# A change to a kernel

A Trainium2 kernel in raw Bass. Each change is traced through the code before it is run; then its result is given, and at the end why.

## The inputs

From the reference program:

~~~python
kernel_name = 'mk_conv_attn_hybrid_d2_conv_nchw512_r2_37b21f'
~~~

The reference program's inputs, by name, type and shape:

~~~text
x: float32 [16, 256, 32, 32]
L0_conv_Wq: float32 [32, 256]
L0_conv_bq: float32 [32]
L0_conv_Wk: float32 [32, 256]
L0_conv_bk: float32 [32]
L0_conv_Wv: float32 [32, 256]
L0_conv_bv: float32 [32]
L0_conv_Wo: float32 [256, 32]
L0_conv_bo: float32 [256]
L0_conv_gamma: float32 [1]
L1_attn_K1_w: float32 [256, 256]
L1_attn_K1_b: float32 [256]
L1_attn_Q1_w: float32 [256, 256]
L1_attn_K2_w: float32 [256, 256]
L1_attn_K2_b: float32 [256]
L1_attn_Q2_w: float32 [256, 256]
L1_attn_V_w: float32 [256, 256]
L1_attn_lambda_q1: float32 [8, 1]
L1_attn_lambda_k1: float32 [8, 1]
L1_attn_lambda_q2: float32 [8, 1]
L1_attn_lambda_k2: float32 [8, 1]
L1_attn_gn_w: float32 [256]
L1_attn_gn_b: float32 [256]
L1_attn_out_w: float32 [256, 256]
L1_attn_out_b: float32 [256]
L1_ffn_router: float32 [256, 8]
L1_ffn_shared_gate: float32 [256, 128]
L1_ffn_shared_up: float32 [256, 128]
L1_ffn_shared_down: float32 [128, 256]
L1_ffn_W_gate: float32 [8, 256, 128]
L1_ffn_W_up: float32 [8, 256, 128]
L1_ffn_W_down: float32 [8, 128, 256]
~~~

## The kernel

This version passes the check below. Parts that the changes do not touch are left out, as marked.

~~~python
from contextlib import ExitStack
import numpy as np
import concourse.bass as bass
from concourse import mybir
F32 = mybir.dt.float32
F32R = mybir.dt.float32r
ACT = mybir.ActivationFunctionType
ALU = mybir.AluOpType
AX = mybir.AxisListType
P = 128
B, C, N = 16, 256, 1024
CT = C // P
NT = N // P
HALF = 512
NH = N // HALF
CR = 32
NR = N // P
HEADS, HD = 8, 32
UNITS = 2 * HEADS
SCALE = float(HD) ** -0.5
E, HID = 8, 128
NE = E + 1
CQ = 256
AUX = 96
KS = AUX + 2
NST, NP, NS = 3, 4, 2
PAIRS = NT // 2
GROUPS = 3
def sum_groups(u):
    return ((0, 1, 2), (3, 4, 5), (6, 7)) if u < UNITS - 1 else ((0, 1, 2), (3, 4, 5))
def alone(u):
    return () if u < UNITS - 1 else (6, 7)
ADDED = [u * NT + kt for u in range(UNITS) for group in sum_groups(u) for kt in group[1:]]
LN_EPS = 1e-5
W_QK = 0
W_V = W_QK + 4 * CT * C
W_O = W_V + CT * C
W_R = W_O + CT * C
W_GU = W_R + CT * E
W_DOWN = W_GU + NE * 2 * CT * HID
W_SEL = W_DOWN + NE * C
W_SPLIT = W_SEL + E
F_QKV = 0
F_WO = F_QKV + CT * 3 * CR
F_ID = F_WO + C
F_BLK = F_ID + P
F_IDX = F_BLK + P
F_VEC = F_IDX + NT * E
(V_BVK, V_BO, V_GAM, V_K1B, V_K2B, V_GNW, V_GNB, V_OUTB, V_LAM) = (
    0, 1, 3, 4, 6, 8, 10, 12, 14)
F_ALL = F_VEC + V_LAM + 32
def adds(tile):
    u, kt = divmod(tile, NT)
    upto = max([kt] + [group[1] for group in sum_groups(u) if kt == group[0]])
    return sum(at <= u * NT + upto for at in ADDED)
def ones_after(u, pair):
    late = {2: (u, 0), 0: (u - 1, 1), 1: (u - 1, 2)}.get(pair)
    return [late] if late and late[0] >= 0 else []
AHEAD = NT + 4
PROJ_BESIDE = ((5, 1), (5, 2), (5, 3), (6, 0))
def back_bank(i, k):
    return (0, 1, 4, 5)[k] if i else (k + 2) % 4
def ring_order():
    before = [("proj", t) for t in range(4)] + [("score", 0, q) for q in range(NT)] + [("turn", 0)]
    before += [("score", *divmod(n, NT)) for n in range(NT, AHEAD)]
    beside = {}
# ... lines 67 to 76 left out
BEFORE, BESIDE = ring_order()
RING = BEFORE + [item for place in sorted(BESIDE) for item in BESIDE[place]]
RING_AT = {item: n for n, item in enumerate(RING)}
SLOT_USES = [len(range(s, UNITS, NST)) for s in range(NST)]
STACK_DMAS, AUX_DMAS = 5, 2
DVE_STEPS = 148
RECIP_AT, HEAD_AT = (4, 5), 6
RECIPS = len(RECIP_AT)
FIRST_STEPS = 14
NORM_AT = (UNITS - 1, 0)
def build(nc, x, w_split, w_full, out):
    ctx = ExitStack()
    with ctx:
        def sb(name, shape, dt=F32):
            return ctx.enter_context(nc.sbuf_tensor(name, shape, dt))
        def sem(name):
            return ctx.enter_context(nc.semaphore(name))
        wh = sb("w_hi", [P, W_SPLIT], F32R)
        wl = sb("w_lo", [P, W_SEL], F32R)
        wf = sb("w_full", [P, F_ALL])
        ones = sb("ones", [P, CR])
        gbo = sb("gamma_bo", [P, CT])
        nlam = sb("minus_lambda", [P, HEADS])
        xin = sb("x_tile", [P, CT, N])
        res = sb("residual", [P, CT, N])
        xh = sb("act_hi", [P, CT, N], F32R)
        xl = sb("act_lo", [P, CT, N], F32R)
        stage = sb("stage", [P, 2, 4, N])
        stack = sb("stack", [P, NST, 2, N], F32R)
        probs = sb("probs", [P, NP, N])
        psums = sb("prob_sums", [P, NS, N])
        vt = sb("v_tokens", [P, NT, C])
        ocm = xin
        oh = sb("o_head", [P, 2, CQ])
        rec = sb("recip_sum", [P, CQ])
        comb_t = stack[:, NST - 1, 0, :]
        nm = sb("minus_max", [P, 2, NT])
        mrow = sb("max_rows", [NT, 2, P], F32R)
        small = sb("small", [P, 160])
        route = sb("route", [P, 6, NT * E])
        ot = route[:, 0:4, :].rearrange("p a n -> p (a n)")
        flat = stage[:, :, :, :].rearrange("p a t n -> p (a t n)")
        xt = flat[:, 0:NT * C].rearrange("p (t c) -> p t c", t=NT)
        vkq_sb = flat[0:3 * CR, 4096:4096 + N]
        vk_sb = vkq_sb[0:2 * CR, :]
        qt_sb = flat[:, 5120:5120 + NR * CR].rearrange("p (r c) -> p r c", r=NR)
        kt_sb = flat[:, 5376:5376 + NR * CR].rearrange("p (r c) -> p r c", r=NR)
        a2_sb = flat[0:CR, 5632:5632 + C]
        at_sb = flat[0:CR, 5888:5888 + 5 * CR].rearrange("p (a c) -> p a c", a=5)
        on_sb = flat[:, 0:CT * N].rearrange("p (t n) -> p t n", t=CT)
        raw_rest = probs[:, :, :].rearrange("p s n -> p (s n)")[:, 0:W_SPLIT - W_DOWN]
        th = flat[:, 0:2 * HALF].rearrange("p (s n) -> p s n", s=2)
        hid = flat[:, 1024:1024 + 2 * HALF].rearrange("p (s n) -> p s n", s=2)
        hh, hl = (stack[:, slot, 0, :].rearrange("p (s n) -> p s n", s=2) for slot in range(2))
        gu = flat[:, 2048:2048 + HALF]
        guu = flat[:, 2560:2560 + HALF]
        lrow = flat[:, 3072:3072 + N]
        last_out = flat[:, 3072:3072 + CT * HALF].rearrange("p (t n) -> p t n", t=CT)
        ps = ctx.enter_context(nc.psum_tensor("psum", [P, 8, HALF], F32))
        def wide(slot):
            return ps[:, 2 - 2 * slot:4 - 2 * slot, :]
        def ident():
            return wf[:, F_ID:F_ID + P]
        def vec(c, n=1, rows=P):
            return wf[0:rows, F_VEC + c:F_VEC + c + n]
        def conv_small(c):
            return small[0:CR, 32 + c:33 + c]
        raw_in, full_in, setup = sem("raw_weights_in"), sem("full_weights_in"), sem("setup_done")
        setup_step = sem("setup_step")
        filled = sem("constants_filled")
        x_in, x_used, res_saved = sem("x_in"), sem("x_used"), sem("residual_saved")
        y_out = [sem(f"y_out{half}") for half in range(NH)]
        step = sem("dve_step")
        q_full, q_ready, vk_full, vk_ready = sem("conv_q_filled"), sem("conv_q_ready"), sem("conv_vk_filled"), sem("conv_vk_ready")
        kt_in, a_full, a_max, a_exp = sem("conv_keys_in"), sem("conv_scores_filled"), sem("conv_max"), sem("conv_exp")
        a_rec, a_ready, a2_full, a2_ready = sem("conv_recip"), sem("conv_probs_ready"), sem("conv_wo_filled"), sem("conv_wo_ready")
        c_full = sem("conv_filled")
        t_full, t_var, t_sd, t_rs = sem("tokens_filled"), sem("ln_var"), sem("ln_sd"), sem("ln_rstd")
        n_act, n_dve = sem("ln_normed_act"), sem("ln_normed_dve")
# ... lines 156 to 161 left out
        st_full, p_ready, pv_done = sem("st_filled"), sem("probs_ready"), sem("pv_done")
        sum_pool, ones_done = sem("sum_by_pool"), sem("ones_done")
        o_free, oh_ready = sem("o_free"), sem("o_head_ready")
        o_in = [sem(f"o_in{s}") for s in range(2)]
        g_stat, g_full, g_var, g_sd, g_coef = sem("gn_stat"), sem("gn_filled"), sem("gn_var"), sem("gn_sd"), sem("gn_coefficients")
        on_ready, on_hi, on_lo = sem("on_ready"), sem("on_hi"), sem("on_lo")
        y1_full, y1_ready = sem("y1_filled"), sem("y1_ready")
        r_full, r_rows, r_z, r_exp, r_comb = sem("router_filled"), sem("router_rows"), sem("router_z"), sem("router_exp"), sem("combine_ready")
        cb_full, cb_hi, cb_lo = sem("combine_filled"), sem("combine_hi"), sem("combine_lo")
        f_full, f_th, f_hid, f_hi, f_lo, f_down, f_out = (
            sem("ffn_filled"), sem("ffn_tanh"), sem("ffn_hidden"), sem("ffn_hidden_hi"), sem("ffn_hidden_lo"), sem("ffn_down"), sem("ffn_out"))
        block = ctx.enter_context(nc.Block())
        @block.sync
        def _(sp):
            sp.dma_start(wf[:, :], w_full).then_inc(full_in, 16)
            sp.dma_start(flat[:, 0:W_DOWN], w_split[:, 0:W_DOWN]).then_inc(raw_in, 16)
            sp.dma_start(raw_rest, w_split[:, W_DOWN:W_SPLIT]).then_inc(raw_in, 16)
            sp.dma_start(xin[:, :, :], x[0].rearrange("(t p) n -> p t n", p=P)).then_inc(x_in, 16)
            def load_keys(n):
                sp.wait_ge(vk_ready, n * NH + NH)
                sp.dma_start(kt_sb.rearrange("p r c -> p (r c)"), vk_sb[CR:2 * CR, :]
                             .rearrange("p (a n) -> p a n", a=4)).then_inc(kt_in, 16)
            load_keys(0)
            def batch(b, following):
                def load_stack(u):
                    s, rows, m = u % NST, slice(HD * (u // 2 % 4), HD * (u // 2 % 4) + HD), u % 2
                    st = stack[:, s, :, :].bitcast(F32)
                    q_parts = ((st[HD:2 * HD, 0, :], stage[rows, 1, 2 * m, :]),
                               (st[2 * HD:3 * HD, 0, :], stage[rows, 0, 2 * m, :]))
                    k_parts = ((st[0:HD, :, :], stage[rows, 0, 2 * m:2 * m + 2, :]),
                               (st[HD:2 * HD, 1, :], stage[rows, 0, 2 * m + 1, :]),
                               (st[2 * HD:3 * HD, 1, :], stage[rows, 1, 2 * m + 1, :]))
                    for t, parts in ((2 * m, q_parts), (2 * m + 1, k_parts)):
                        if u < 2:
                            sp.wait_ge(ring_free, b * len(RING) + RING_AT["proj", t] + 1)
                        elif u >= NST and t == 2 * m:
                            sp.wait_ge(st_full, b * 2 * UNITS * NT + (u - NST + 1) * 2 * NT)
                        for dst, src in parts:
                            sp.dma_start(dst, src).then_inc(stack_in[s], 16)
                def load_aux(u):
                    sp.wait_ge(ring_free, b * len(RING) + RING_AT["turn", u] + 1)
                    for part in range(2):
                        sp.dma_start(stack[AUX + part:AUX + part + 1, u % NST, 0, :].bitcast(F32)
                                     .rearrange("p (t n) -> p t n", t=NT),
                                     mrow[:, part, :].bitcast(F32)).then_inc(aux_in[u % NST], 16)
                def save_head(h):
                    sp.wait_ge(oh_ready, b * HEADS + h + 1)
                    for c in range(4):
                        sp.dma_start(ocm[HD * (h % 4):HD * (h % 4) + HD, h // 4, c * CQ:(c + 1) * CQ],
                                     oh[HD * c:HD * c + HD, h % 2, :]).then_inc(o_in[h % 2], 16)
                for u in range(NST):
                    load_stack(u)
                load_aux(0)
                for u in range(UNITS):
                    if u and u - 1 + NST < UNITS:
                        load_stack(u - 1 + NST)
                    if u + 1 < UNITS:
                        load_aux(u + 1)
                    if u % 2 and u >= 3:
                        save_head((u - 3) // 2)
                save_head(HEADS - 1)
                sp.wait_ge(on_lo, b * NH * CT + NH * CT)
                sp.dma_start(xin[:, :, :], x[following].rearrange("(t p) n -> p t n", p=P)).then_inc(x_in, 16)
                load_keys(b + 1)
                for half in range(NH):
                    sp.wait_ge(f_out, b * NH * CT + CT + CT * (half + 1))
                    cols = slice(half * HALF, (half + 1) * HALF)
                    sp.dma_start(out[b].rearrange("(t p) n -> p t n", p=P)[:, :, cols],
                                 last_out if half else res[:, :, cols]).then_inc(y_out[half], 16)
            with sp.Fori(0, B - 1) as b:
                batch(b, b + 1)
            batch(B - 1, B - 1)
            sp.wait_ge(y_out[0], B * 16)
            sp.wait_ge(y_out[1], (B + 1) * 16)
        @block.gpsimd
        def _(pool):
            nc.gpsimd.memset(ones[:, :], 1.0).then_inc(filled, 1)
            pool.wait_ge(filled, 1)
            nc.gpsimd.memset(stack[AUX:P, :, :, :].bitcast(F32), 1.0).then_inc(filled, 1)
            with pool.Fori(0, B) as b:
                def add_head(h):
                    pool.wait_ge(o_free, b * UNITS + 2 * h + 2)
                    nc.gpsimd.tensor_tensor(oh[:, h % 2, :], oh[:, h % 2, :], ot[:, :],
                                            ALU.add).then_inc(oh_ready, 1)
                for u in range(UNITS):
                    for g, group in enumerate(sum_groups(u)):
                        n = u * GROUPS + g
                        total = psums[:, n % NS, :]
                        for kt in group[1:]:
                            k = u * NT + kt
                            pool.wait_ge(p_ready, b * 2 * UNITS * NT + 2 * k + 2)
                            if kt == group[1] and n >= NS:
                                pool.wait_ge(ones_done, b * UNITS * GROUPS + n - NS + 1)
                            if kt > group[1]:
                                pool.wait_ge(sum_pool, b * len(ADDED) + adds(k) - 1)
                            first = probs[:, (k - 1) % NP, :] if kt == group[1] else total
                            nc.gpsimd.tensor_tensor(total, first, probs[:, k % NP, :], ALU.add).then_inc(sum_pool, 1)
                        if g == 0 and u % 2 and u >= 3:
                            add_head((u - 3) // 2)
        @block.scalar
        def _(act):
            act.wait_ge(raw_in, 32)
            nc.scalar.activation(wh[:, 0:W_DOWN], flat[:, 0:W_DOWN], ACT.Copy).then_inc(setup, 1)
            nc.scalar.activation(wh[:, W_DOWN:W_SPLIT], raw_rest, ACT.Copy).then_inc(setup, 1)
            act.wait_ge(full_in, 16)
            act.wait_ge(setup_step, 2)
            nc.scalar.activation(small[:, 16:32], small[:, 0:16], ACT.Exp).then_inc(setup_step, 1)
            def conv_vk(n, half):
                act.wait_ge(vk_full, n * NH + half + 1)
                nc.scalar.activation(vkq_sb[:, half * HALF:(half + 1) * HALF], ps[0:3 * CR, 2 + half, :],
                                     ACT.Identity, bias=vec(V_BVK, rows=3 * CR)).then_inc(vk_ready, 1)
            def conv_exp(n):
                act.wait_ge(a_max, n + 1)
                nc.scalar.activation(at_sb[:, 0, :], ps[0:CR, 7, C:C + CR], ACT.Exp, bias=conv_small(0),
                                     accum_out=conv_small(1)).then_inc(a_exp, 1)
            act.wait_ge(setup, 7)
            conv_vk(0, 0)
            conv_vk(0, 1)
            conv_exp(0)
            def normalise(n, i):
                act.wait_ge(t_var, n * 2 + i + 1)
                nc.scalar.activation(small[:, 64:72], small[:, 56:64], ACT.Sqrt).then_inc(t_sd, 1)
                act.wait_ge(t_rs, n * 2 + i + 1)
                for k in range(2):
                    for tt in (2 * k, 2 * k + 1):
                        last = nc.scalar.activation(
                            xt[:, tt, :], ps[:, 6 + k, (tt % 2) * C:(tt % 2 + 1) * C], ACT.Identity,
                            bias=small[:, 80 + tt:81 + tt], scale=small[:, 72 + tt:73 + tt])
                    last.then_inc(n_act, 1)
            normalise(0, 0)
            with act.Fori(0, B) as b:
                def layer_norm(i):
                    for k in range(4):
                        act.wait_ge(back_full, b * 8 + 4 * i + k + 1)
                        cols = slice((k // 2) * HALF, (k // 2 + 1) * HALF)
                        nc.scalar.activation(xh[:, k % 2, cols], ps[:, back_bank(i, k), :], ACT.Copy).then_inc(back_hi, 1)
                layer_norm(0)
                def project(n):
                    g, t = divmod(n, 4)
                    act.wait_ge(ring_full, b * len(RING) + RING_AT["proj", n] + 1)
                    dst = stage[:, 0, t, :].bitcast(F32R)
                    src = wide(RING_AT["proj", n] % 2).rearrange("p h n -> p (h n)")
                    if t % 2 == 0:
                        ins = nc.scalar.activation(dst, src, ACT.Copy, scale=SCALE)
                    else:
                        ins = nc.scalar.activation(dst, src, ACT.Identity,
                                                   bias=vec((V_K1B, V_K2B)[t // 2] + g))
                    ins.then_inc(proj_hi, 1)
                act.wait_ge(y_out[1], b * 16 + 16)
                for t in range(4):
                    project(t)
                for k in range(4):
                    act.wait_ge(v_full, b * 4 + k + 1)
                    nc.scalar.activation(vt[:, 2 * k:2 * k + 2, :],
                                         ps[:, 4 + k, :].rearrange("p (t c) -> p t c", t=2),
                                         ACT.Copy).then_inc(v_ready, 1)
                for u in range(UNITS):
                    for kt in range(NT):
                        k = u * NT + kt
                        if k >= NP:
                            act.wait_ge(pv_done, b * UNITS * NT + k - NP + 1)
                            if k == NP or adds(k - NP) > adds(k - NP - 1):
                                act.wait_ge(sum_pool, b * len(ADDED) + adds(k - NP))
                        for half in range(2):
                            act.wait_ge(st_full, b * 2 * UNITS * NT + 2 * k + half + 1)
                            nc.scalar.activation(probs[:, k % NP, half * HALF:(half + 1) * HALF],
                                                 ps[:, 4 + half, :], ACT.Exp).then_inc(p_ready, 1)
                        for item in BESIDE[u, kt // 2] if kt % 2 == 0 else []:
                            if item[0] == "proj":
                                if item[1] == 4:
                                    for s in range(NST):
                                        done = len(range(s, 8, NST))
                                        act.wait_ge(stack_in[s], (b * SLOT_USES[s] + done) * STACK_DMAS * 16)
                                project(item[1])
                def norm_coefficients(t):
                    act.wait_ge(g_var, b * CT + t + 1)
                    nc.scalar.activation(small[:, 104 + t:105 + t], small[:, 102 + t:103 + t], ACT.Sqrt,
                                         bias=small[:, 111:112]).then_inc(g_sd, 1)
                    act.wait_ge(g_coef, b * CT + t + 1)
                def norm_heads(t, half, dst):
                    return nc.scalar.activation(dst[:, t, half * HALF:(half + 1) * HALF], ocm[:, t, half * HALF:(half + 1) * HALF],
                                                ACT.Identity, scale=small[:, 106 + t:107 + t], bias=small[:, 108 + t:109 + t])
                norm_coefficients(0)
                for s in range(2):
                    act.wait_ge(o_in[s], (b * (HEADS // 2) + HEADS // 4) * 4 * 16)
                for half in range(NH):
                    norm_heads(0, half, on_sb)
                    norm_heads(0, half, xh).then_inc(on_hi, 1)
                norm_coefficients(1)
                for s in range(2):
                    act.wait_ge(o_in[s], (b + 1) * (HEADS // 2) * 4 * 16)
                for half in range(NH):
                    norm_heads(1, half, xh).then_inc(on_hi, 1)
                normalise(b, 1)
                layer_norm(1)
                for half in range(NH):
                    conv_vk(b + 1, half)
                act.wait_ge(r_z, b + 1)
                nc.scalar.activation(route[:, 1, :], route[:, 0, :], ACT.Exp).then_inc(r_exp, 1)
                def hidden_hi(i):
                    act.wait_ge(f_hid, b * NH * NE + i + 1)
                    if i >= 2:
                        act.wait_ge(f_down, b * NH * NE + i - 1)
                    nc.scalar.activation(hh[:, i % 2, :], hid[:, i % 2, :], ACT.Copy).then_inc(f_hi, 1)
                for i in range(NH * NE):
                    if i == 3:
                        nc.scalar.activation(last_out, res[:, :, HALF:N], ACT.Copy).then_inc(res_saved, 1)
                    if i == 1:
                        act.wait_ge(cb_full, b + 1)
                        nc.scalar.activation(comb_t[0:E, :], ps[0:E, 0:2, :].rearrange("p h n -> p (h n)"),
                                             ACT.Copy).then_inc(cb_hi, 1)
                    if i == NE + 1:
                        conv_exp(b + 1)
                    act.wait_ge(f_full, b * NH * NE + i + 1)
                    if i >= 2:
                        act.wait_ge(f_hid, b * NH * NE + i - 1)
                    nc.scalar.activation(th[:, i % 2, :], ps[:, 2 + 3 * (i % 2), :], ACT.Tanh,
                                         scale=0.5).then_inc(f_th, 1)
                    if i:
                        hidden_hi(i - 1)
                hidden_hi(NH * NE - 1)
                normalise(b + 1, 0)
        @block.vector
        def _(dve):
            v = nc.vector
            dve.wait_ge(full_in, 16)
            lam = wf[:, F_VEC + V_LAM:F_VEC + V_LAM + 32].rearrange("p (m a h) -> p m a h", m=2, a=2)
            for m in range(2):
                v.tensor_tensor(small[:, 8 * m:8 * m + 8], lam[:, m, 0, :], lam[:, m, 1, :],
                                ALU.mult).then_inc(setup_step, 1)
            v.tensor_scalar(gbo[:, :], vec(V_BO, 2), vec(V_GAM), None, ALU.mult).then_inc(setup, 1)
            dve.wait_ge(setup_step, 3)
            v.tensor_tensor(small[:, 40:48], small[:, 24:32], small[:, 16:24], ALU.subtract).then_inc(setup_step, 1)
            dve.wait_ge(setup_step, 4)
            v.tensor_scalar(nlam[:, :], small[:, 40:48], -0.2, None, ALU.add).then_inc(setup, 1)
            dve.wait_ge(setup, 4)
            v.tensor_tensor(wl[:, 0:W_DOWN], flat[:, 0:W_DOWN], wh[:, 0:W_DOWN], ALU.subtract).then_inc(setup, 1)
            v.tensor_tensor(wl[:, W_DOWN:W_SEL], raw_rest[:, 0:W_SEL - W_DOWN], wh[:, W_DOWN:W_SEL],
                            ALU.subtract).then_inc(setup, 1)
            dve.wait_ge(setup, 6)
            v.memset(small[:, 111:112], LN_EPS).then_inc(setup, 1)
            v.memset(small[:, 1:2], 0.0).then_inc(f_out, CT)
            v.memset(small[:, 0:1], 0.0).then_inc(y_out[1], 16)
            def conv_q(n):
                dve.wait_ge(q_full, n + 1)
                v.tensor_copy(qt_sb, ps[:, 7, 0:NR * CR].rearrange("p (r c) -> p r c", r=NR)).then_inc(q_ready, 1)
            def conv_max(n):
                dve.wait_ge(a_full, n + 1)
                v.tensor_reduce(conv_small(0), ps[0:CR, 7, C:C + CR], AX.X, ALU.max, negate=True).then_inc(a_max, 1)
            def conv_probs(n):
                dve.wait_ge(a_exp, n + 1)
                v.reciprocal(conv_small(2), conv_small(1)).then_inc(a_rec, 1)
                dve.wait_ge(a_rec, n + 1)
                v.tensor_scalar(at_sb[:, 1:5, :], at_sb[:, 0:1, :].broadcast_to([CR, 4, CR]), conv_small(2),
                                None, ALU.mult).then_inc(a_ready, 1)
            def conv_wo(n):
                dve.wait_ge(a2_full, n + 1)
                v.tensor_scalar(a2_sb, ps[0:CR, 7, 0:C], vec(V_GAM, rows=CR), None, ALU.mult).then_inc(a2_ready, 1)
            def residual(n, half):
                cols = slice(half * HALF, (half + 1) * HALF)
                for t in range(CT):
                    k = CT * half + t
                    dve.wait_ge(c_full, n * 4 + 1 + k)
                    v.scalar_tensor_tensor(res[:, t, cols], ps[:, 2 + k, :], gbo[:, t:t + 1], xin[:, t, cols],
                                           ALU.add, ALU.add).then_inc(x_used, 1)
            conv_q(0)
            conv_max(0)
            conv_probs(0)
            conv_wo(0)
            for half in range(NH):
                residual(0, half)
            taken = [0]
            def link_from(base, ins):
                taken[0] += 1
                ins.then_inc(step, 1)
                dve.wait_ge(step, base + taken[0])
            def statistics(n, i, base):
# ... lines 439 to 450 left out
                v.scalar_tensor_tensor(small[:, 88:96], small[:, 88:96], 0.25, small[:, 88:96],
                                       ALU.mult, ALU.mult).then_inc(step, 1)
                taken[0] += 1
                link_from(base, v.tensor_scalar(small[:, 48:56], small[:, 48:56], 1.0 / C, LN_EPS, ALU.mult, ALU.add))
                v.tensor_tensor(small[:, 56:64], small[:, 48:56], small[:, 88:96], ALU.add).then_inc(t_var, 1)
            def normalise(n, i, base):
                dve.wait_ge(t_sd, n * 2 + i + 1)
                link_from(base, v.reciprocal(small[:, 72:80], small[:, 64:72]))
                v.scalar_tensor_tensor(small[:, 80:88], small[:, 40:48], -0.5, small[:, 72:80],
                                       ALU.mult, ALU.mult).then_inc(t_rs, 1)
                dve.wait_ge(t_rs, n * 2 + i + 1)
                for k in range(2, 4):
                    for tt in (2 * k, 2 * k + 1):
                        last = v.tensor_scalar(xt[:, tt, :], ps[:, 2 + k, (tt % 2) * C:(tt % 2 + 1) * C],
                                               small[:, 72 + tt:73 + tt], small[:, 80 + tt:81 + tt],
                                               ALU.mult, ALU.add)
                    last.then_inc(n_dve, 1)
            statistics(0, 0, 0)
            normalise(0, 0, 0)
            assert taken[0] == FIRST_STEPS, taken[0]
            with dve.Fori(0, B) as b:
                taken[0] = 0
                base = b * DVE_STEPS + FIRST_STEPS
                def link(ins):
                    link_from(base, ins)
                def layer_norm(i):
                    for k in range(4):
                        cols = slice((k // 2) * HALF, (k // 2 + 1) * HALF)
                        dve.wait_ge(back_hi, b * 8 + 4 * i + k + 1)
                        v.tensor_tensor(xl[:, k % 2, cols], ps[:, back_bank(i, k), :], xh[:, k % 2, cols],
                                        ALU.subtract).then_inc(back_lo, 1)
                layer_norm(0)
                def ring_step(item):
# ... lines 484 to 494 left out
                    elif item[0] == "score":
                        _, u, q = item
                        v.tensor_reduce(nm[:, u % 2, q:q + 1], flat_in, AX.X, ALU.max,
                                        negate=True).then_inc(ring_free, 1)
                    else:
                        u = item[1]
# ... lines 501 to 507 left out
                def sum_recips(u, part):
                    if part == 0:
                        dve.wait_ge(ones_done, b * UNITS * GROUPS + (u + 1) * GROUPS)
                        if u:
                            dve.wait_ge(o_free, b * UNITS + u)
                    cols = slice(part * CQ // RECIPS, (part + 1) * CQ // RECIPS)
                    taken[0] += 1
                    v.reciprocal(rec[:, cols], ps[:, 6 + u % 2, CQ + cols.start:CQ + cols.stop]).then_inc(step, 1)
                def head_out(u):
                    h, bank = u // 2, 6 + u % 2
                    dve.wait_ge(step, base + taken[0])
                    if u % 2 == 0:
                        if h >= 2:
                            dve.wait_ge(o_in[h % 2], (b * (HEADS // 2) + h // 2) * 4 * 16)
                        v.tensor_tensor(oh[:, h % 2, :], ps[:, bank, 0:CQ], rec[:, :], ALU.mult).then_inc(o_free, 1)
                    else:
                        if h:
                            dve.wait_ge(oh_ready, b * HEADS + h)
                        v.scalar_tensor_tensor(ot[:, :], ps[:, bank, 0:CQ], nlam[:, h:h + 1], rec[:, :],
                                               ALU.mult, ALU.mult).then_inc(o_free, 1)
                def head_statistics(h):
                    dve.wait_ge(oh_ready, b * HEADS + h + 1)
                    v.bn_stats(small[:, 112 + 6 * h:118 + 6 * h], oh[:, h % 2, :]).then_inc(step, 1)
                    taken[0] += 1
                def norm_sums(t):
                    dve.wait_ge(step, base + taken[0])
                    means = small[:, 113 + 24 * t:135 + 24 * t:3]
                    v.tensor_copy(small[:, 0:8], means).then_inc(step, 1)
                    taken[0] += 1
                    link(v.tensor_tensor(small[:, 40:48], means, means, ALU.mult))
                    link(v.scalar_tensor_tensor(small[:, 8:16], small[:, 114 + 24 * t:136 + 24 * t:3], 2.0 / CQ, small[:, 40:48],
                                                ALU.mult, ALU.add))
                    v.tensor_reduce(small[:, 88 + 4 * t:92 + 4 * t], small[:, 0:16].rearrange("p (a n) -> p a n", n=4), AX.X,
                                    ALU.add).then_inc(g_stat, 1)
                def norm_variance(t):
                    dve.wait_ge(g_full, b * CT + t + 1)
                    groups = ps[:, 2 + 2 * t, 0:4].rearrange("p (a s) -> p a s", s=2)
                    for side in range(2):
                        rows = slice(64 * side, 64 * side + 64)
                        v.tensor_copy(small[rows, 96 + 2 * t:98 + 2 * t], groups[rows, :, side]).then_inc(step, 1)
                        taken[0] += 1
                    dve.wait_ge(step, base + taken[0])
                    mean, square = small[:, 96 + 2 * t:97 + 2 * t], small[:, 97 + 2 * t:98 + 2 * t]
                    v.scalar_tensor_tensor(small[:, 102 + t:103 + t], mean, mean, square, ALU.mult, ALU.subtract,
                                           reverse1=True).then_inc(g_var, 1)
                def norm_rest(t):
                    scale, mean = small[:, 106 + t:107 + t], small[:, 96 + 2 * t:97 + 2 * t]
                    dve.wait_ge(g_sd, b * CT + t + 1)
                    link(v.reciprocal(scale, small[:, 104 + t:105 + t]))
                    link(v.tensor_tensor(scale, scale, vec(V_GNW + t), ALU.mult))
                    v.scalar_tensor_tensor(small[:, 108 + t:109 + t], mean, scale, vec(V_GNB + t), ALU.mult, ALU.subtract,
                                           reverse1=True).then_inc(g_coef, 1)
                    dve.wait_ge(g_coef, b * CT + t + 1)
                def norm_low(t, half):
                    cols = slice(half * HALF, (half + 1) * HALF)
                    dve.wait_ge(on_hi, b * NH * CT + NH * t + half + 1)
                    v.tensor_tensor(xl[:, t, cols], on_sb[:, t, cols], xh[:, t, cols],
                                    ALU.subtract).then_inc(on_lo, 1)
                def beside_score(u, kt):
                    if u and kt in RECIP_AT:
                        sum_recips(u - 1, RECIP_AT.index(kt))
                    if u and kt == HEAD_AT:
                        head_out(u - 1)
                    if u % 2 and u >= 3 and kt == NT - 1:
                        head_statistics((u - 3) // 2)
# ... lines 573 to 602 left out
                for half in range(NH):
                    cols = slice(half * HALF, (half + 1) * HALF)
                    v.tensor_scalar(on_sb[:, 1, cols], ocm[:, 1, cols], small[:, 107:108],
                                    small[:, 109:110], ALU.mult, ALU.add).then_inc(on_ready, 1)
                    dve.wait_ge(on_ready, b * NH + half + 1)
                    norm_low(1, half)
# ... lines 609 to 616 left out
                def r3(i):
                    return route[:, i, :].rearrange("p (t e) -> p t e", t=NT)
                def wide8(col):
                    return small[:, col:col + NT].unsqueeze(2).broadcast_to([P, NT, E])
# ... lines 621 to 641 left out
                link(v.tensor_tensor(r3(2), r3(2), r3(3), ALU.add))
                v.tensor_tensor(r3(5), r3(2), r3(0), ALU.mult).then_inc(r_comb, 1)
                def hidden_lo(i):
                    dve.wait_ge(f_hi, b * NH * NE + i + 1)
                    v.tensor_tensor(hl[:, i % 2, :], hid[:, i % 2, :], hh[:, i % 2, :], ALU.subtract).then_inc(f_lo, 1)
                def sum_out(half):
                    dve.wait_ge(f_down, b * NH * NE + (half + 1) * NE)
                    for t in range(CT):
                        cols = slice(half * HALF, (half + 1) * HALF)
                        onto = last_out[:, t, :] if half else res[:, t, cols]
                        v.tensor_tensor(onto, ps[:, t, :], onto, ALU.add).then_inc(f_out, 1)
                for i in range(NH * NE):
# ... lines 654 to 667 left out
                    if i:
                        dve.wait_ge(f_hid, b * NH * NE + i)
                    link(v.scalar_tensor_tensor(gu, th[:, i % 2, :], 1.0, ps[:, bank, :], ALU.add, ALU.mult))
                    if i >= 2:
                        dve.wait_ge(f_lo, b * NH * NE + i - 1)
                    if e == 0:
                        v.scalar_tensor_tensor(hid[:, i % 2, :], gu, 0.5, ps[:, bank + 1, :],
                                               ALU.mult, ALU.mult).then_inc(f_hid, 1)
                    else:
                        link(v.tensor_tensor(guu, gu, ps[:, bank + 1, :], ALU.mult))
                        v.tensor_tensor(hid[:, i % 2, :], guu, ps[:, bank + 2, :], ALU.mult).then_inc(f_hid, 1)
                    if i:
                        hidden_lo(i - 1)
# ... lines 681 to 687 left out
                statistics(b + 1, 0, base)
                normalise(b + 1, 0, base)
                sum_out(1)
                assert taken[0] == DVE_STEPS, taken[0]
        @block.tensor
        def _(pe):
            mm = nc.tensor.matmul
            def split_mm(dst, w, wn, act_cols, first=True, last=True):
                n, ins = 0, None
                for kt in range(CT):
                    for wt, xx in ((wh, xh), (wl, xh), (wh, xl)):
                        ins = mm(dst, wt[:, w + kt * wn[0]:w + kt * wn[0] + wn[1]], xx[:, kt, act_cols],
                                 start=(first and n == 0), stop=(last and n == 3 * CT - 1))
                        n += 1
                return ins
            pe.wait_ge(full_in, 16)
            pe.wait_ge(setup, 6)
            pe.wait_ge(filled, 2)
            wqvk = wf[:, F_QKV:F_QKV + CT * 3 * CR].rearrange("p (t w) -> p t w", t=CT)
            def conv_q(n):
                rows = slice(2 * CR, 3 * CR)
                qr = vkq_sb[rows, :].rearrange("p (m r) -> p r m", r=NR)
                for r in range(NR):
                    last = nc.tensor.transpose(ps[:, 7, r * CR:(r + 1) * CR], qr[:, r, :],
                                               wf[rows, F_ID + 2 * CR:F_ID + 3 * CR])
                last.then_inc(q_full, 1)
            def conv_vk(n, half):
                if half == 0:
                    pe.wait_ge(x_in, n * 16 + 16)
                for kt in range(CT):
                    last = mm(ps[0:3 * CR, 2 + half, :], wqvk[:, kt, :],
                              xin[:, kt, half * HALF:(half + 1) * HALF], start=(kt == 0), stop=(kt == CT - 1))
                last.then_inc(vk_full, 1)
            def conv_scores(n):
                pe.wait_ge(q_ready, n + 1)
                pe.wait_ge(kt_in, n * 16 + 16)
                for r in range(NR):
                    last = mm(ps[0:CR, 7, C:C + CR], qt_sb[:, r, :], kt_sb[:, r, :], start=(r == 0), stop=(r == NR - 1))
                last.then_inc(a_full, 1)
            def conv_wo(n):
                pe.wait_ge(a_ready, n + 1)
                mm(ps[:, 7, 0:C], at_sb[:, 1:5, :].rearrange("p a c -> p (a c)"), wf[0:CR, F_WO:F_WO + C],
                   start=True, stop=True).then_inc(a2_full, 1)
            def conv_last(k):
                mm(ps[:, 2 + k, :], a2_sb[:, (k % 2) * P:(k % 2 + 1) * P],
                   vk_sb[0:CR, (k // 2) * HALF:(k // 2 + 1) * HALF], start=True, stop=True).then_inc(c_full, 1)
            for half in range(NH):
                conv_vk(0, half)
            pe.wait_ge(vk_ready, NH)
            conv_q(0)
            conv_scores(0)
            conv_wo(0)
            pe.wait_ge(a2_ready, 1)
            for k in range(4):
                conv_last(k)
            def tokens(n, i):
                for tt in range(NT):
                    if tt % 4 == 0:
                        pe.wait_ge((x_used, y1_ready)[i], n * 4 + tt // 2 + 2)
                    for ct in range(CT):
                        last = nc.tensor.transpose(ps[:, 4 + (tt // 2 + 2) % 4, (tt % 2) * C + ct * P:(tt % 2) * C + ct * P + P],
                                                   res[:, ct, tt * P:(tt + 1) * P], ident())
                    if tt % 2:
                        last.then_inc(t_full, 1)
            tokens(0, 0)
            with pe.Fori(0, B) as b:
# ... lines 754 to 809 left out
                def ones_mm(u, tile, last):
                    for c in range(4):
                        ins = mm(ps[HD * c:HD * c + HD, 6 + u % 2, CQ:2 * CQ], ones[:, :],
                                 tile[:, c * CQ:(c + 1) * CQ], start=False, stop=last, skip_group_check=True)
                    return ins
                def add_up(u, g):
                    pe.wait_ge(sum_pool, b * len(ADDED) + adds(u * NT + sum_groups(u)[g][-1]))
                    ones_mm(u, psums[:, (u * GROUPS + g) % NS, :], g == len(sum_groups(u)) - 1).then_inc(ones_done, 1)
                def norm_groups(t):
                    pe.wait_ge(g_stat, b * CT + t + 1)
                    mm(ps[:, 2 + 2 * t, 0:4], wf[:, F_BLK:F_BLK + P], small[:, 88 + 4 * t:92 + 4 * t],
                       start=True, stop=True).then_inc(g_full, 1)
                def values(tt):
                    n = 0
                    for kt in range(CT):
                        for xx, wt in ((xh, wh), (xh, wl), (xl, wh)):
                            last = mm(ps[:, 4 + tt // 2, (tt % 2) * C:(tt % 2 + 1) * C], xx[:, kt, tt * P:(tt + 1) * P],
                                      wt[:, W_V + kt * C:W_V + (kt + 1) * C], start=(n == 0), stop=(n == 5))
                            n += 1
                    if tt % 2:
                        last.then_inc(v_full, 1)
# ... lines 831 to 835 left out
                for u in range(UNITS):
                    s = u % NST
                    pe.wait_ge(aux_in[s], (b * SLOT_USES[s] + u // NST + 1) * AUX_DMAS * 16)
                    for pair in range(PAIRS):
                        for kt in (2 * pair, 2 * pair + 1):
                            k = u * NT + kt
                            for half in range(NH):
                                if k >= 1:
                                    pe.wait_ge(p_ready, b * 2 * UNITS * NT + 2 * k + half - 1)
                                mm(ps[:, 4 + half, :], stack[0:KS, s, 1, kt * P:(kt + 1) * P],
                                   stack[0:KS, s, 0, half * HALF:(half + 1) * HALF], start=True,
                                   stop=True).then_inc(st_full, 1)
                            if kt % 2 == 0:
                                for item in BESIDE[u, pair]:
# ... lines 850 to 881 left out
                def down(i):
                    half, e = divmod(i, NE)
                    pe.wait_ge(f_lo, b * NH * NE + i + 1)
                    if e == 0 and half:
                        pe.wait_ge(f_out, b * NH * CT + 2 * CT)
                    for t in range(CT):
                        col = W_DOWN + e * C + t * P
                        for n, (wt, hx) in enumerate(((wh, hh), (wl, hh), (wh, hl))):
                            last = mm(ps[:, t, :], wt[:, col:col + P], hx[:, i % 2, :],
                                      start=(e == 0 and n == 0), stop=(e == NE - 1 and n == 2))
                    last.then_inc(f_down, 1)
                for i in range(NH * NE):
                    half, e = divmod(i, NE)
                    cols = slice(half * HALF, (half + 1) * HALF)
                    if i == 0:
                        pe.wait_ge(vk_ready, b * NH + 2 * NH)
                    if i == NE + 1:
                        conv_scores(b + 1)
# ... lines 900 to 913 left out
                    if i == NE + 2:
                        pe.wait_ge(a2_ready, b + 2)
                    if e:
                        last = mm(ps[:, bank + 2, :], wh[:, W_SEL + e - 1:W_SEL + e].broadcast_to([P, P]), comb_t[:, cols],
                                  start=True, stop=True)
                    last.then_inc(f_full, 1)
                    if i == NE + 1:
# ... lines 921 to 932 left out
def kernel(**inputs):
    import concourse.bacc as bacc
    from concourse.bass_utils import run_bass_kernel_spmd
    a = {k: np.asarray(v) for k, v in inputs.items()}
    def by_rows(w):
        return w.reshape(CT, P, -1).transpose(1, 0, 2).reshape(P, -1)
    def spread(vec):
        return np.broadcast_to(vec.reshape(1, -1), (P, vec.size))
    def column(vec):
        return vec.reshape(-1, P).T
    def pad(w):
        return np.concatenate([w, np.zeros((P - w.shape[0], w.shape[1]), np.float32)])
    L0, L1, L2 = "L0_conv_", "L1_attn_", "L1_ffn_"
    parts = [by_rows(a[L1 + n].T) for n in ("Q1_w", "K1_w", "Q2_w", "K2_w", "V_w", "out_w")]
    parts.append(by_rows(a[L2 + "router"]))
    parts += [by_rows(a[L2 + "shared_gate"]), by_rows(a[L2 + "shared_up"])]
    for e in range(E):
        parts += [by_rows(a[L2 + "W_gate"][e]), by_rows(a[L2 + "W_up"][e])]
    parts += [a[L2 + "shared_down"]] + [a[L2 + "W_down"][e] for e in range(E)]
    sel = np.zeros((P, E), np.float32)
    for e in range(E):
        sel[e, e] = sel[32 + e, e] = 0.5
    parts.append(sel)
    w_split = np.ascontiguousarray(np.concatenate(parts, 1))
    qvk = np.concatenate([a[L0 + "Wv"].T, a[L0 + "Wk"].T, a[L0 + "Wq"].T], 1)
    blk = np.full((P, P), 1 / (4 * P), np.float32)
    idx = np.tile(E - np.arange(E, dtype=np.float32), (P, NT))
    full = [by_rows(qvk)]
    full += [pad(a[L0 + "Wo"].T), np.eye(P, dtype=np.float32), blk, idx]
    full += [pad(np.concatenate([a[L0 + n] for n in ("bv", "bk", "bq")])[:, None]), column(a[L0 + "bo"]),
             spread(a[L0 + "gamma"]), column(a[L1 + "K1_b"]), column(a[L1 + "K2_b"]), column(a[L1 + "gn_w"]),
             column(a[L1 + "gn_b"]), column(a[L1 + "out_b"])]
    full += [spread(a[L1 + "lambda_" + n]) for n in ("q1", "k1", "q2", "k2")]
    w_full = np.ascontiguousarray(np.concatenate(full, 1))
    arrays = {"x_dram": np.ascontiguousarray(a["x"].reshape(B, C, N)), "w_split_dram": w_split,
              "w_full_dram": w_full}
    nc = bacc.Bacc("TRN2", target_bir_lowering=False, num_devices=1)
    args = [nc.dram_tensor(k, w.shape, mybir.dt.from_np(w.dtype), kind="ExternalInput").ap()
            for k, w in arrays.items()]
    out = nc.dram_tensor("y_dram", (B, C, N), F32, kind="ExternalOutput").ap()
    build(nc, *args, out)
    r = run_bass_kernel_spmd(nc, [arrays], core_ids=[0])
    return r.results[0]["y_dram"].reshape(B, C, 32, 32)
~~~

## The check

Each version is built for the chip and then run in the instruction-level simulator with its race detector on. The run must end, and the outputs must be finite and agree with the reference within bounds. A version can fail by a data race, a semaphore race, a deadlock, NaN or inf, wrong values, a read of memory that it has not written, or a refusal by the build. The simulator fills memory that was never written with NaN and refuses most reads of bytes that still belong to an earlier tile.

## Change 1, to the kernel above

~~~diff
--- before.py
+++ after.py
@@ -46,9 +46,9 @@
 F_BLK = F_ID + P
 F_IDX = F_BLK + P
 F_VEC = F_IDX + NT * E
-(V_BVK, V_BO, V_GAM, V_K1B, V_K2B, V_GNW, V_GNB, V_OUTB, V_LAM) = (
-    0, 1, 3, 4, 6, 8, 10, 12, 14)
-F_ALL = F_VEC + V_LAM + 32
+(V_BVK, V_BO, V_GAM, V_K1B, V_K2B, V_GNW, V_GNB, V_OUTB, V_LAM, V_BQ) = (
+    0, 1, 3, 4, 6, 8, 10, 12, 14, 46)
+F_ALL = F_VEC + V_BQ + CR
 def adds(tile):
     u, kt = divmod(tile, NT)
     upto = max([kt] + [group[1] for group in sum_groups(u) if kt == group[0]])
@@ -113,15 +113,15 @@
         nm = sb("minus_max", [P, 2, NT])
         mrow = sb("max_rows", [NT, 2, P], F32R)
         small = sb("small", [P, 160])
+        bqvk = small[0:3 * CR, 36:37]
         route = sb("route", [P, 6, NT * E])
         ot = route[:, 0:4, :].rearrange("p a n -> p (a n)")
         flat = stage[:, :, :, :].rearrange("p a t n -> p (a t n)")
         xt = flat[:, 0:NT * C].rearrange("p (t c) -> p t c", t=NT)
-        vkq_sb = flat[0:3 * CR, 4096:4096 + N]
-        vk_sb = vkq_sb[0:2 * CR, :]
+        qvk_sb = flat[0:3 * CR, 4096:4096 + N]
         qt_sb = flat[:, 5120:5120 + NR * CR].rearrange("p (r c) -> p r c", r=NR)
         kt_sb = flat[:, 5376:5376 + NR * CR].rearrange("p (r c) -> p r c", r=NR)
-        a2_sb = flat[0:CR, 5632:5632 + C]
+        a2_sb = flat[CR:2 * CR, 5632:5632 + C]
         at_sb = flat[0:CR, 5888:5888 + 5 * CR].rearrange("p (a c) -> p a c", a=5)
         on_sb = flat[:, 0:CT * N].rearrange("p (t n) -> p t n", t=CT)
         raw_rest = probs[:, :, :].rearrange("p s n -> p (s n)")[:, 0:W_SPLIT - W_DOWN]
@@ -174,12 +174,14 @@
         @block.sync
         def _(sp):
             sp.dma_start(wf[:, :], w_full).then_inc(full_in, 16)
+            sp.dma_start(bqvk[0:CR], w_full[0:1, F_VEC + V_BQ:F_VEC + V_BQ + CR].rearrange("o c -> c o")).then_inc(full_in, 16)
+            sp.dma_start(bqvk[CR:3 * CR], w_full[0:2 * CR, F_VEC + V_BVK:F_VEC + V_BVK + 1]).then_inc(full_in, 16)
             sp.dma_start(flat[:, 0:W_DOWN], w_split[:, 0:W_DOWN]).then_inc(raw_in, 16)
             sp.dma_start(raw_rest, w_split[:, W_DOWN:W_SPLIT]).then_inc(raw_in, 16)
             sp.dma_start(xin[:, :, :], x[0].rearrange("(t p) n -> p t n", p=P)).then_inc(x_in, 16)
             def load_keys(n):
                 sp.wait_ge(vk_ready, n * NH + NH)
-                sp.dma_start(kt_sb.rearrange("p r c -> p (r c)"), vk_sb[CR:2 * CR, :]
+                sp.dma_start(kt_sb.rearrange("p r c -> p (r c)"), qvk_sb[2 * CR:3 * CR, :]
                              .rearrange("p (a n) -> p a n", a=4)).then_inc(kt_in, 16)
             load_keys(0)
             def batch(b, following):
@@ -263,13 +265,13 @@
             act.wait_ge(raw_in, 32)
             nc.scalar.activation(wh[:, 0:W_DOWN], flat[:, 0:W_DOWN], ACT.Copy).then_inc(setup, 1)
             nc.scalar.activation(wh[:, W_DOWN:W_SPLIT], raw_rest, ACT.Copy).then_inc(setup, 1)
-            act.wait_ge(full_in, 16)
+            act.wait_ge(full_in, 48)
             act.wait_ge(setup_step, 2)
             nc.scalar.activation(small[:, 16:32], small[:, 0:16], ACT.Exp).then_inc(setup_step, 1)
             def conv_vk(n, half):
                 act.wait_ge(vk_full, n * NH + half + 1)
-                nc.scalar.activation(vkq_sb[:, half * HALF:(half + 1) * HALF], ps[0:3 * CR, 2 + half, :],
-                                     ACT.Identity, bias=vec(V_BVK, rows=3 * CR)).then_inc(vk_ready, 1)
+                nc.scalar.activation(qvk_sb[:, half * HALF:(half + 1) * HALF], ps[0:3 * CR, 2 + half, :],
+                                     ACT.Identity, bias=bqvk).then_inc(vk_ready, 1)
             def conv_exp(n):
                 act.wait_ge(a_max, n + 1)
                 nc.scalar.activation(at_sb[:, 0, :], ps[0:CR, 7, C:C + CR], ACT.Exp, bias=conv_small(0),
@@ -416,7 +418,7 @@
                                 None, ALU.mult).then_inc(a_ready, 1)
             def conv_wo(n):
                 dve.wait_ge(a2_full, n + 1)
-                v.tensor_scalar(a2_sb, ps[0:CR, 7, 0:C], vec(V_GAM, rows=CR), None, ALU.mult).then_inc(a2_ready, 1)
+                v.tensor_scalar(a2_sb, ps[CR:2 * CR, 7, 0:C], wf[CR:2 * CR, F_VEC + V_GAM:F_VEC + V_GAM + 1], None, ALU.mult).then_inc(a2_ready, 1)
             def residual(n, half):
                 cols = slice(half * HALF, (half + 1) * HALF)
                 for t in range(CT):
@@ -705,11 +707,10 @@
             pe.wait_ge(filled, 2)
             wqvk = wf[:, F_QKV:F_QKV + CT * 3 * CR].rearrange("p (t w) -> p t w", t=CT)
             def conv_q(n):
-                rows = slice(2 * CR, 3 * CR)
-                qr = vkq_sb[rows, :].rearrange("p (m r) -> p r m", r=NR)
+                qr = qvk_sb[0:CR, :].rearrange("p (m r) -> p r m", r=NR)
                 for r in range(NR):
                     last = nc.tensor.transpose(ps[:, 7, r * CR:(r + 1) * CR], qr[:, r, :],
-                                               wf[rows, F_ID + 2 * CR:F_ID + 3 * CR])
+                                               wf[0:CR, F_ID:F_ID + CR])
                 last.then_inc(q_full, 1)
             def conv_vk(n, half):
                 if half == 0:
@@ -730,7 +731,7 @@
                    start=True, stop=True).then_inc(a2_full, 1)
             def conv_last(k):
                 mm(ps[:, 2 + k, :], a2_sb[:, (k % 2) * P:(k % 2 + 1) * P],
-                   vk_sb[0:CR, (k // 2) * HALF:(k // 2 + 1) * HALF], start=True, stop=True).then_inc(c_full, 1)
+                   qvk_sb[CR:2 * CR, (k // 2) * HALF:(k // 2 + 1) * HALF], start=True, stop=True).then_inc(c_full, 1)
             for half in range(NH):
                 conv_vk(0, half)
             pe.wait_ge(vk_ready, NH)
@@ -954,15 +955,15 @@
         sel[e, e] = sel[32 + e, e] = 0.5
     parts.append(sel)
     w_split = np.ascontiguousarray(np.concatenate(parts, 1))
-    qvk = np.concatenate([a[L0 + "Wv"].T, a[L0 + "Wk"].T, a[L0 + "Wq"].T], 1)
+    qvk = np.concatenate([a[L0 + "Wq"].T, a[L0 + "Wv"].T, a[L0 + "Wk"].T], 1)
     blk = np.full((P, P), 1 / (4 * P), np.float32)
     idx = np.tile(E - np.arange(E, dtype=np.float32), (P, NT))
     full = [by_rows(qvk)]
     full += [pad(a[L0 + "Wo"].T), np.eye(P, dtype=np.float32), blk, idx]
-    full += [pad(np.concatenate([a[L0 + n] for n in ("bv", "bk", "bq")])[:, None]), column(a[L0 + "bo"]),
+    full += [pad(np.concatenate([a[L0 + "bv"], a[L0 + "bk"]])[:, None]), column(a[L0 + "bo"]),
              spread(a[L0 + "gamma"]), column(a[L1 + "K1_b"]), column(a[L1 + "K2_b"]), column(a[L1 + "gn_w"]),
              column(a[L1 + "gn_b"]), column(a[L1 + "out_b"])]
-    full += [spread(a[L1 + "lambda_" + n]) for n in ("q1", "k1", "q2", "k2")]
+    full += [spread(a[L1 + "lambda_" + n]) for n in ("q1", "k1", "q2", "k2")] + [spread(a[L0 + "bq"])]
     w_full = np.ascontiguousarray(np.concatenate(full, 1))
     arrays = {"x_dram": np.ascontiguousarray(a["x"].reshape(B, C, N)), "w_split_dram": w_split,
               "w_full_dram": w_full}
~~~

### Trace

1. The diff, in order.
 - Constants: `V_BQ` = 46 is new. `F_ALL` goes from `F_VEC` + 46 to `F_VEC` + 78, so `wf` grows by 128 bytes per partition.
 - `bqvk = small[0:3 * CR, 36:37]` is a new name for existing bytes.
 - `vkq_sb`/`vk_sb` become `qvk_sb`, same bytes, with row order q, v, k. `a2_sb` moves to partitions 32-63.
 - SP: two new DMAs into `bqvk`, both incrementing `full_in`. `load_keys` reads partitions 64-95.
 - ACT: the `full_in` wait goes from 16 to 48, and the bias becomes `bqvk`.
 - DVE `conv_wo`: PSUM bank 7 rows 32-63, gamma from rows 32-63.
 - PE `conv_q`: rows 0-31 with the identity at rows 0-31. `conv_last` takes both operands from rows 32-63.
 - Host: weight order q, v, k; the bias column holds bv, bk; bq is spread at the end.

2. Does the host layout match the offsets? The vector columns are bvk 1, bo 2, gamma 1, then K1_b, K2_b, gn_w, gn_b and out_b at 2 each, which ends at 14. Four lambdas of 8 end at 46, where `V_BQ` begins, and 32 bq columns end at 78. The first small DMA takes [1, 32] viewed as [32, 1] into partitions 0-31. The second takes column `V_BVK`, rows 0-63, into partitions 32-95, which are bv then bk. The biases line up with the q, v, k rows.

3. Does the tighter space still fit? In bytes per partition: `wh` 40032, `wl` 40000, `wf` 846 × 4 = 3384, `ones`, `gbo` and `nlam` 128 + 8 + 32. The four [CT, N] tensors take 32768, `stage` 32768, `stack` 24576, `probs` 16384, `psums` and `vt` 16384. Then `oh` 2048, `rec` 1024, `nm` 64, `mrow` 1024, `small` 640, `route` 1536. The sum is 212800. Rounding `gbo` and `wf` up to 32 bytes gives 212832. The Trainium skill's page on SBUF gives about 208 KiB usable, which is 212992. It fits by 160 bytes if that figure is exact.

4. Are the `conv_q` operands right? `qr` is rows 0-31, [32, 128] per r, and `wf[0:CR, F_ID:F_ID + CR]` is the 32 × 32 identity in those partitions. Both operands start at 0, and the output is ps bank 7, [128, 32]. Keys are at 64-95, which `load_keys` reads after `vk_ready` reaches n·2+2. Shapes and row meaning agree.

5. Does PSUM bank 7 hold the `conv_wo` product in rows 32-63? The stationary operand is `at_sb[:, 1:5, :]`, four copies of the same [32, 32] probabilities, giving 128 output rows. Copy 1 lies in output rows 32-63. Gamma is spread over all partitions. The DVE input, scalar and output all start at 32. `conv_last` then has `a2_sb` and the v rows both at 32-63, K = 32, in banks 2-5. `a2_ready` and `vk_ready` order those reads.

6. Is column 36 of `small` kept for all batches? Printed users are 0:32, 32:35, 40:48, 48:64, 64:96, 96:112 and 112:160. None touches 36. The left-out parts of `statistics` and the routing code may use others; those lines are not decided here.

7. Who waits for the `bqvk` bytes? ACT runs `act.wait_ge(full_in, 48)` before `conv_vk(0, 0)`. Three DMAs of 16 give exactly 48, so at 48 all have landed. No later DMA increments `full_in` in the printed lines, and no cycle forms: DVE's first two `setup_step` increments need only its own wait on `full_in`.

8. What do the other waits on `full_in` mean now? DVE still starts with `dve.wait_ge(full_in, 16)`, and PE with `pe.wait_ge(full_in, 16)`. Before the change one DMA supplied the only 16. Now SP issues three back to back with no wait between them:
 `sp.dma_start(wf[:, :], w_full).then_inc(full_in, 16)`, then two on `bqvk`. The total is 48, and 16 is no longer tied to the first.

9. Could issue order on SP close this? The Trainium skill's page on DMA says each participating engine posts its own +1, that completion is not FIFO per issuing engine, and that with two DMAs in flight on one semaphore the count can be filled by the later one's early completions. The `wf` copy has 128 partitions, so k = 16, about 433 KB. Some engines can add for `wf` and then again for a bias DMA while another engine has added nothing. For example, eight engines at 2 and eight at 0 make 16 with `wf` only partly landed. The threshold 16 can be met by different sets of increments.

10. Does a line downstream protect PE? PE also needs `setup` at 6. That takes ACT's two copies plus DVE's `gbo`, `nlam` and both `wl` writes. `nlam` follows `setup_step` 4, which follows ACT's Exp, which follows `full_in` 48. So PE's reads of `wf` are ordered through ACT, though its own wait at 16 remains ambiguous.

11. Does one protect DVE? Directly after its wait at 16 it runs `v.tensor_tensor(small[:, 8 * m:8 * m + 8], lam[:, m, 0, :], lam[:, m, 1, :], ...)` for m = 0 and 1, then `gbo` from `vec(V_BO, 2)` and `vec(V_GAM)`. All read `wf`. ACT's wait on 48 comes on another engine, and ACT next waits for `setup_step` 2, which these very reads produce. DVE's first contact with ACT is `dve.wait_ge(setup_step, 3)`, after those reads. Nothing else orders them with the `wf` DMA.

12. Is the new shared use like others in the kernel? `raw_in` is waited at 32 for its two DMAs, and `aux_in` at whole multiples of `AUX_DMAS * 16`. In both, the threshold is the whole sum. `full_in` at 16 out of 48 is a partial sum with all three in flight.

13. Weighing. Layout, operand partitions, PSUM rows and space close. The unseen users of `small` column 36 are a lesser risk. What stands is the unchanged `wait_ge(full_in, 16)` on DVE and PE, met by any mix of increments from three unordered DMAs, with DVE's reads of `wf` behind it. The ambiguous wait is there in every schedule and comes at the first instructions. It is both the cause of the unordered `wf` read and ahead of it, so the forecast is a semaphore race, with a data race on `wf` as the nearest alternative label.

Verdict before the run: it fails with a semaphore race (chance of passing: 10 in 100).

### Result

The version was refused by the build.

~~~text
ValueError: Your last dimension for w_full_dram ap.ap=[[846, 64]] isn't contiguous! This results in O(n) DMAs for 1 element each. Fix or silence with `dma_start(..., allow_slow_non_contiguous=True)` or `with nc.allow_non_contiguous_dma(reason=...)`, which add [1, 1] padding
  line 974, in kernel: build(nc, *args, out)
  line 174, in build: @block.sync
  line 178, in _: sp.dma_start(bqvk[CR:3 * CR], w_full[0:2 * CR, F_VEC + V_BVK:F_VEC + V_BVK + 1]).then_inc(full_in, 16)
~~~

## Trying a fix

The message refuses the second small DMA. Its DRAM source, `w_full[0:2 * CR, F_VEC + V_BVK:F_VEC + V_BVK + 1]`, takes one column of 64 rows. The new `F_ALL` makes each row 800 + 46 = 846 elements, so `ap=[[846, 64]]` is 64 single elements spaced 846 apart. The change set this off by adding that DMA to assemble `bqvk`. A repair must deliver bq, bv, bk to partitions 0-95 without reading a DRAM column. The contiguous `w_full` load already places a host-ordered column there, so both small DMAs and `bqvk` can go. Widening the spread row inside `wf` would cost 256 bytes, more than is left. This also returns `full_in` to one DMA of 16, closing the race of steps 8 to 11.

~~~diff
--- before.py
+++ after.py
@@ -47,7 +47,7 @@
 F_IDX = F_BLK + P
 F_VEC = F_IDX + NT * E
-(V_BVK, V_BO, V_GAM, V_K1B, V_K2B, V_GNW, V_GNB, V_OUTB, V_LAM, V_BQ) = (
-    0, 1, 3, 4, 6, 8, 10, 12, 14, 46)
-F_ALL = F_VEC + V_BQ + CR
+(V_BQVK, V_BO, V_GAM, V_K1B, V_K2B, V_GNW, V_GNB, V_OUTB, V_LAM) = (
+    0, 1, 3, 4, 6, 8, 10, 12, 14)
+F_ALL = F_VEC + V_LAM + 32
 def adds(tile):
     u, kt = divmod(tile, NT)
@@ -114,5 +114,4 @@
         mrow = sb("max_rows", [NT, 2, P], F32R)
         small = sb("small", [P, 160])
-        bqvk = small[0:3 * CR, 36:37]
         route = sb("route", [P, 6, NT * E])
         ot = route[:, 0:4, :].rearrange("p a n -> p (a n)")
@@ -175,6 +174,4 @@
         def _(sp):
             sp.dma_start(wf[:, :], w_full).then_inc(full_in, 16)
-            sp.dma_start(bqvk[0:CR], w_full[0:1, F_VEC + V_BQ:F_VEC + V_BQ + CR].rearrange("o c -> c o")).then_inc(full_in, 16)
-            sp.dma_start(bqvk[CR:3 * CR], w_full[0:2 * CR, F_VEC + V_BVK:F_VEC + V_BVK + 1]).then_inc(full_in, 16)
             sp.dma_start(flat[:, 0:W_DOWN], w_split[:, 0:W_DOWN]).then_inc(raw_in, 16)
             sp.dma_start(raw_rest, w_split[:, W_DOWN:W_SPLIT]).then_inc(raw_in, 16)
@@ -266,5 +263,5 @@
             nc.scalar.activation(wh[:, 0:W_DOWN], flat[:, 0:W_DOWN], ACT.Copy).then_inc(setup, 1)
             nc.scalar.activation(wh[:, W_DOWN:W_SPLIT], raw_rest, ACT.Copy).then_inc(setup, 1)
-            act.wait_ge(full_in, 48)
+            act.wait_ge(full_in, 16)
             act.wait_ge(setup_step, 2)
             nc.scalar.activation(small[:, 16:32], small[:, 0:16], ACT.Exp).then_inc(setup_step, 1)
@@ -272,5 +269,5 @@
                 act.wait_ge(vk_full, n * NH + half + 1)
                 nc.scalar.activation(qvk_sb[:, half * HALF:(half + 1) * HALF], ps[0:3 * CR, 2 + half, :],
-                                     ACT.Identity, bias=bqvk).then_inc(vk_ready, 1)
+                                     ACT.Identity, bias=vec(V_BQVK, rows=3 * CR)).then_inc(vk_ready, 1)
             def conv_exp(n):
                 act.wait_ge(a_max, n + 1)
@@ -961,8 +958,8 @@
     full = [by_rows(qvk)]
     full += [pad(a[L0 + "Wo"].T), np.eye(P, dtype=np.float32), blk, idx]
-    full += [pad(np.concatenate([a[L0 + "bv"], a[L0 + "bk"]])[:, None]), column(a[L0 + "bo"]),
+    full += [pad(np.concatenate([a[L0 + n] for n in ("bq", "bv", "bk")])[:, None]), column(a[L0 + "bo"]),
              spread(a[L0 + "gamma"]), column(a[L1 + "K1_b"]), column(a[L1 + "K2_b"]), column(a[L1 + "gn_w"]),
              column(a[L1 + "gn_b"]), column(a[L1 + "out_b"])]
-    full += [spread(a[L1 + "lambda_" + n]) for n in ("q1", "k1", "q2", "k2")] + [spread(a[L0 + "bq"])]
+    full += [spread(a[L1 + "lambda_" + n]) for n in ("q1", "k1", "q2", "k2")]
     w_full = np.ascontiguousarray(np.concatenate(full, 1))
     arrays = {"x_dram": np.ascontiguousarray(a["x"].reshape(B, C, N)), "w_split_dram": w_split,
~~~

The refused DMA is gone, and the bias column follows the q, v, k rows. `wf` returns to 814 columns, so space is as before the change, and every wait on `full_in` counts the whole sum again. The remaining risk lies in what the build had not reached: operands of `conv_wo` and `conv_last` at partitions 32-63, and an omitted line that names an old view. The printed rows all agree, so passing is likely. Chance of passing: 90 in 100.

The patched version passed the check.

The run confirms that the layout without both small DMAs passes in the simulator; it was not run on a chip. It cures the refusal and gives up `bqvk` and `V_BQ`, keeping the row order q, v, k. The race of steps 8 to 11 was not run by itself. "A repair must deliver ... without reading a DRAM column" is too strong: the message offers `allow_slow_non_contiguous=True`.

## Why change 1 failed

The rule comes from the builder's message: in a raw Bass kernel like this one, a DMA's access pattern with a strided last dimension is refused, unless the code explicitly allows it. The Trainium skill's page on DMA gives the cost behind it, one descriptor per element. The values were not in question. Before the change the bias was read as `vec(V_BVK, rows=3 * CR)` from `wf`, which one load with contiguous rows fills, so no DMA took a column.

On a chip. The build refuses this version, so no program exists and nothing reaches a chip.

The trace in hindsight. Step 2 holds in what it states but stops short: it checks only that the values meet the right rows, not that the builder takes the DMA. Writing out the source pattern with its step and count would have shown a strided last dimension. Step 3 had `wf` at 846 words, so the stride was in hand. Recounted, its total of 212800 bytes holds.

Steps 8, 9 and 11 name a separate fault: three loads add to `full_in` while DVE and PE still wait for 16, and DVE reads `wf` directly behind that wait. By the DMA page's account of increments from several loads in flight the reasoning is sound, but it was not run, as the build stopped first. The patched version lacks this fault: one load adds 16, and the waits for 16 count all of it. Step 13 is the false one: it counts the layout as closed and ranks the race first without asking whether the builder would accept each new operand.

To carry over. When a change adds a DMA or alters its access pattern, for example to take one column of a row-major DRAM tensor, write out the [step, count] pairs of the DRAM side with any one-wide dimension dropped and see whether the last step is 1, or whether the code explicitly allows another. Do this before weighing any race on the semaphore the DMA increments.
